# A change to a kernel

A Trainium2 kernel in raw Bass. Each change is traced through the code before it is run; then its result is given, and at the end why.

## The inputs

From the reference program:

~~~python
kernel_name = 'mk_xattn_seq_d1_seqx_r2_0a49e6'
~~~

The reference program's inputs, by name, type and shape:

~~~text
x: float32 [8, 1024, 512]
ctx_1024: float32 [8, 64, 512]
L0_xattn_wq: float32 [512, 512]
L0_xattn_wk: float32 [512, 512]
L0_xattn_wv: float32 [512, 512]
L0_xattn_bq: float32 [512]
L0_xattn_bk: float32 [512]
L0_xattn_bv: float32 [512]
L0_xattn_wo: float32 [512, 512]
L0_xattn_bo: float32 [512]
L0_xattn_ln1_g: float32 [512]
L0_xattn_ln1_b: float32 [512]
L0_xattn_ln2_g: float32 [512]
L0_xattn_ln2_b: float32 [512]
L0_xattn_w1: float32 [512, 2048]
L0_xattn_b1: float32 [2048]
L0_xattn_w2: float32 [2048, 512]
L0_xattn_b2: float32 [512]
~~~

## The kernel

This version passes the check below. Parts that the changes do not touch are left out, as marked.

~~~python
from contextlib import ExitStack
import numpy as np
import concourse.bass as bass
from concourse import mybir
F32 = mybir.dt.float32
F16 = mybir.dt.float16
BF16 = mybir.dt.bfloat16
I32 = mybir.dt.int32
ALU = mybir.AluOpType
ACT = mybir.ActivationFunctionType
AX_X = mybir.AxisListType.X
AX_XY = mybir.AxisListType.XY
P = 128
D = 512
KT = D // P
HEADS = 16
HD = D // HEADS
GH = P // HD
BATCH = 8
SQ = 1024
SC = 64
NCTX = BATCH * SC
FF = 2048
NJ = FF // P
CHUNK = 512
TT = CHUNK // P
HALF = CHUNK // 2
NCHUNK = BATCH * SQ // CHUNK
NPAIR = HEADS // 2
EPS = 1e-5
MASKED = -(2.0 ** 120)
LN_SCALE = 2.0 ** 10
PROB_SCALE = 2.0 ** 14
# ... lines 34 to 51 stand in the diff
    eng.wait_ge(sem, value)
def cross_attention_block(nc, x, context, wq, wk, wv, bq, bk, bv, wo, bo,
                          ln1_g, ln1_b, ln2_g, ln2_b, w1, b1, w2, b2, out):
    x_tiles = x.rearrange("b (n p) d -> (b n) p d", p=P)
    out_tiles = out.rearrange("b (n p) d -> (b n) p d", p=P)
    ctx_rows = context.rearrange("b s d -> (b s) d").rearrange("(n p) d -> p n d", p=P)
    with ExitStack() as ctx:
# ... lines 59 to 62 left out
        wq_hi, wq_lo = (sb(n, [P, KT, D], F16) for n in ("wq_hi", "wq_lo"))
        wo_hi, wo_lo = (sb(n, [P, KT, D], F16) for n in ("wo_hi", "wo_lo"))
        w1_all = sb("w1_all", [P, 2 * KT * FF], F16)
        PIECE = KT * D
        w1_pairs = w1_all[:, :].rearrange("p (n a k m) -> p n a k m", n=FF // D, a=2, k=KT)
        w2_all = sb("w2_all", [P, 2 * NJ * D], F16)
        w2_pairs = w2_all[:, :].rearrange("p (k a n) -> p k a n", k=NJ, a=2)
        w2_hi, w2_lo = w2_pairs[:, :, 0], w2_pairs[:, :, 1]
        PIECE = KT * D
# ... lines 72 to 78 left out
        early = [w1_all[:, n * PIECE:(n + 1) * PIECE].rearrange("p (k n) -> p k n", k=KT) for n in range(6)]
        wk_hi, wk_lo, wv_hi, wv_lo, ctxT_hi, ctxT_lo = early
        early_f32 = w1_all[:, 6 * PIECE:].bitcast(F32)
        bv_row = early_f32[:, 0:D]
        kv_full = [early_f32[:, (1 + n) * D:(2 + n) * D] for n in range(2)]
        bias_rows_sb = w1_all[:, 0:2 * D].bitcast(F32)
        w2_raw = [w1_all[:, 2 * n * PIECE:2 * (n + 1) * PIECE].bitcast(F32).rearrange("p (k n) -> p k n", k=KT)
                  for n in range(FF // D // 2, FF // D)]
        ARENA = 39 * D
        arena = sb("arena", [P, ARENA], F32)
        used = [0]
        def carve(words):
            used[0] += words
            assert used[0] <= ARENA
            return arena[:, used[0] - words:used[0]]
        NG = 4
        q_full = [carve(CHUNK) for _ in range(2)]
        kblk = carve(KT * GH * SC).bitcast(F16).rearrange("p (a g h k) -> p a g h k", a=2, g=KT, h=GH)
# ... lines 97 to 104 stand in the diff
        g_pair = [carve(CHUNK).bitcast(F16).rearrange("p (a n) -> p a n", a=2) for _ in range(NG)]
        raw2_at = used[0]
        x1_b = carve(TT * D)
        hT_b = carve(KT * CHUNK)
        x1 = [v.rearrange("p (t n) -> p t n", t=TT) for v in (x1_a, x1_b)]
        hT = [v.bitcast(F16).rearrange("p (a k n) -> p a k n", a=2, k=KT) for v in (hT_a, hT_b)]
        def raw(at, n):
            return arena[:, at + n * PIECE:at + (n + 1) * PIECE].rearrange("p (k n) -> p k n", k=KT)
        ctx_raw, wk_raw, wv_raw, wq_raw, wo_raw = (raw(raw_at, n) for n in range(5))
        w2_raw += [raw(raw2_at, n) for n in range(2)]
        x_sb = sb("x_sb", [P, TT, D], F32)
        xhat = sb("xhat", [P, 2, D], F32)
        act_T = sb("act_T", [P, 2, KT, CHUNK], F16)
        aT_hi, aT_lo = act_T[:, 0], act_T[:, 1]
        qT = sb("qT", [P, 2, KT, CHUNK], F16)
        qT_hi, qT_lo = qT[:, 0], qT[:, 1]
        kT_sb = sb("kT_sb", [P, 2, KT, NCTX], F16)
        v_sb = sb("v_sb", [P, 2, BATCH, D], F16)
# ... lines 123 to 129 left out
        N1, N2 = FF // D, NJ // KT
        W2_ORDER = (2, 3, 0, 1)
        NV = 6 * KT + NJ
        vec_rows = sb("vec_rows", [NV, P], F32)
        cols = sb("cols", [P, NV], F32)
        BQ, BK, G1, B1LN, G2, B2LN, B1F = (KT * n for n in range(7))
        bqp = sb("bqp", [P, KT], F32)
        bkp = sb("bkp", [P, KT], F32)
        b1p = sb("b1p", [P, NJ], F32)
        gs1 = sb("gs1", [P, KT], F32)
        gs2 = sb("gs2", [P, KT], F32)
        MC, MK, MV, MBK, MBV, MQ, MG1, MBQ, M1, M2, MG2, MB1, MO = (*range(9), 8 + N1, 8 + N1 + N2, 9 + N1 + N2,
                                                                10 + N1 + N2)
        ROUNDS = (slice(MC, MQ), slice(MQ, M1), slice(M1, MO + 1))
        maxima = sb("maxima", [P, MO + 1], F32)
        gmax = sb("gmax", [P, MO + 1], F32)
        LC, LK, LV, LBK, LBV, LQ, LBQ, L1, L2, LO, LBG = range(11)
# ... lines 147 to 150 left out
        AC, AK, AV, SK, SV, CK, CV, AQ, SQ_, CQ, CE, A1, A2, AO, SG, C1, C2, CO = range(18)
# ... lines 152 to 157 left out
        smax = sb("smax", [P, TT, HEADS], F32)
        ssum = sb("ssum", [P, TT, HEADS], F32)
        rsum = sb("rsum", [P, TT, HEADS], F32)
        def col(n):
            return scales[:, n:n + 1]
# ... lines 163 to 169 stand in the diff
        w_loaded = [sem(f"w_loaded{n}") for n in range(NW)]
        W_K, W_V, W_Q, W_O, W_1, W_2 = 0, 1, 2, 3, 4, 8
        ctx_loaded = sem("ctx_loaded")
        vecs_loaded = sem("vecs_loaded")
        bv_loaded = sem("bv_loaded")
# ... lines 175 to 180 left out
        bias_rows_ps, bias_rows_set, biases_ps = ([sem(f"{n}{i}") for i in range(2)] for n in (
            "bias_rows_ps", "bias_rows_set", "biases_ps"))
        max_ready, gmax_ready, scales_ready = ([sem(f"{n}{i}") for i in range(3)] for n in (
            "max_ready", "gmax_ready", "scales_ready"))
# ... lines 185 to 201 left out
        (t_ps, q_ps, s_ps, z_ps, v_ps, o_ps, h_ps, ff1_done, ff2_done) = (sem(n) for n in (
            "t_ps", "q_ps", "s_ps", "z_ps", "v_ps", "o_ps", "h_ps", "ff1_done", "ff2_done"))
        t_hi, t_lo, q_out, q_hi, q_lo, s_max, s_sub, e_set, s_sum, s_rec, p_norm = (sem(n) for n in (
# ... lines 205 to 213 left out
        CONV_K = convert_pieces(wk_raw, lambda k: col(AK), wk_hi, wk_lo)
        CONV_V = convert_pieces(wv_raw, lambda k: col(AV), wv_hi, wv_lo)
        CONV_Q = convert_pieces(wq_raw, lambda k: gs1[:, k:k + 1], wq_hi, wq_lo)
        CONV_O = convert_pieces(wo_raw, lambda k: col(AO), wo_hi, wo_lo)
# ... lines 218 to 220 left out
        def convert_w2(n):
            conv_w2[n] = convert_pieces(w2_raw[n], lambda k: col(A2), w2_hi[:, n * KT:(n + 1) * KT],
# ... lines 223 to 228 left out
        def conversions_at(c, position):
            if isinstance(c, int) and c == 0:
                n = position - CONV_FROM
                return [CONV_Q + n] if 0 <= n < CONV_FIRST - CONV_Q else []
            if isinstance(c, int) and c == 1:
                n = [2 * position, 2 * position + 1] if position < 2 else [position + 2]
# ... lines 235 to 242 stand in the diff
            with eng.Fori(0, BATCH - 1 - loads) as i:
                slot(2 * i + 2, 0, True, True, i + 1)
                slot(2 * i + 3, 1, True, True, None)
            if loads:
                slot(NCHUNK - 2, 0, True, True, BATCH - 1)
# ... lines 248 to 251 left out
        def _(sp):
# ... lines 253 to 258 left out
            sp.dma_start(wk_raw, wk.rearrange("(k p) n -> p k n", p=P)).then_inc(w_loaded[W_K], 16)
            sp.dma_start(wv_raw, wv.rearrange("(k p) n -> p k n", p=P)).then_inc(w_loaded[W_V], 16)
            sp.dma_start(bv_row, bv.rearrange("(a n) -> a n", a=1).to_broadcast([P, D])).then_inc(bv_loaded, 16)
            sp.dma_start(wq_raw, wq.rearrange("(k p) n -> p k n", p=P)).then_inc(w_loaded[W_Q], 16)
            for t in range(TT):
                sp.dma_start(x_sb[:, t], x_tiles[t]).then_inc(x_loaded[t], 16)
            for v, dst in ((bo, bo_row[:, :]), (b2, b2_row[:, :])):
                sp.dma_start(dst, v.rearrange("(a n) -> a n", a=1).to_broadcast([P, D])).then_inc(rows_loaded, 16)
            sp.dma_start(wo_raw, wo.rearrange("(k p) n -> p k n", p=P)).then_inc(w_loaded[W_O], 16)
            for n in range(N1):
                sp.dma_start(w1_raw[n], w1[:, n * D:(n + 1) * D].rearrange("(k p) n -> p k n", p=P)
                             ).then_inc(w_loaded[W_1 + n], 16)
            def load_w2(n):
                sp.dma_start(w2_raw[n], w2[n * D:(n + 1) * D, :].rearrange("(k p) n -> p k n", p=P)
                             ).then_inc(w_loaded[W_2 + n], 16)
# ... lines 274 to 276 left out
            for a in range(2):
                for half in (slice(0, SC), slice(SC, P)):
                    sp.dma_start(v_sb[half, a, 1::2, :], v_sb[SC:P, a, 0::2, :]).then_inc(v_moved, 16)
# ... lines 280 to 282 left out
            for a in range(2):
                sp.dma_start(v_sb[SC:P, a, 0::2, :], v_sb[0:SC, a, 0::2, :]).then_inc(v_moved, 16)
            def slot(c, par, attn, ff, batch):
                if not isinstance(c, int) or c < NCHUNK - 1:
                    for t in range(TT):
                        sp.wait_ge(x1_set, 4 * c + t + 1)
                        sp.dma_start(x_sb[:, t], x_tiles[4 * c + (TT + t)]).then_inc(x_loaded[t], 16)
# ... lines 290 to 297 left out
        def _(pool):
# ... lines 299 to 303 left out
            nc.gpsimd.affine_select(out=causal[:, :, :], in_=causal[:, :, :], compare_op=ALU.is_ge, fill=MASKED,
                                    base=0, pattern=[[0, GH], [-1, SC]], channel_multiplier=1).then_inc(const_set, 1)
            def reduce_maxima(n):
                pool.wait_ge(max_ready[n], 1)
                nc.gpsimd.partition_all_reduce(gmax[:, ROUNDS[n]], maxima[:, ROUNDS[n]], P,
                                               bass.bass_isa.ReduceOp.max).then_inc(gmax_ready[n], 1)
# ... lines 310 to 318 left out
            def slot(c, par, attn, ff, batch):
                if not attn:
                    return
                first = isinstance(c, int) and c == 0
# ... lines 323 to 325 left out
                if batch is not None:
                    wait(pool, v_ps, 4 * c)
                    if first:
                        pool.wait_ge(kv_out, KT)
                    for a in range(2):
                        keys = kT_sb[:, a, :, bass.ds(batch * SC, SC)]
                        nc.gpsimd.tensor_tensor(
                            kblk[:, a], keys.unsqueeze(2).to_broadcast([P, KT, GH, SC]),
                            mask_k[:, :].unsqueeze(1).unsqueeze(3).to_broadcast([P, KT, GH, SC]),
                            ALU.mult).then_inc(blk_set, 1)
                    if first:
                        pool.wait_ge(v_moved, 6 * 16)
                    for a in range(2):
                        vals = v_sb[:, a, bass.ds(batch, 1), :].rearrange("p b (g n) -> p (b g) n", g=NPAIR)
                        nc.gpsimd.tensor_tensor(vblk[:, a], vals,
                                                mask_v[:, :].unsqueeze(1).to_broadcast([P, NPAIR, 2 * HD]),
                                                ALU.mult).then_inc(blk_set, 1)
                if first:
                    pool.wait_ge(rows_loaded, 2 * 16)
                for t in range(TT):
                    pool.wait_ge(ln_out, 8 * c + t + 1)
                    nc.gpsimd.tensor_tensor(x_sb[:, t], x_sb[:, t], bo_row[:, :], ALU.add).then_inc(xb_set, 1)
# ... lines 348 to 350 left out
                for t in range(TT):
                    pool.wait_ge(s_rec, 4 * c + t + 1)
                    pr = probs[t].rearrange("p (h k) -> p h k", k=SC)
                    nc.gpsimd.tensor_tensor(pr, pr, rsum[:, t, :].unsqueeze(2).to_broadcast([P, HEADS, SC]),
                                            ALU.mult).then_inc(p_norm, 1)
# ... lines 356 to 366 left out
        def _(act):
            def convert(n):
                src, scale, hi, lo = conversions[n]
                for piece in range(N2):
                    if n == conv_w2[piece] - KT:
                        act.wait_ge(conv_lo, conv_w1[piece])
                    if n == conv_w1[piece] - KT and piece >= N1 // 2:
                        act.wait_ge(conv_lo, conv_w2[piece - N1 // 2])
                nc.scalar.activation(hi, src, ACT.Copy, scale=scale).then_inc(conv_hi, 1)
            def magnitudes(n):
# ... lines 377 to 385 stand in the diff
            act.wait_ge(ctxT_ps, 1)
            act.wait_ge(scales_ready[0], 1)
            for k in range(KT):
                nc.scalar.activation(ctxT_hi[:, k], ctxT_banks[k], ACT.Copy, scale=col(AC)).then_inc(ctx_hi, 1)
                convert(k)
            bias_rows(0, P, q_full[0][:, 0:P])
            for n in range(CONV_K, CONV_V):
                convert(n)
            act.wait_ge(kv_scales_ready, 1)
            for m in range(KT):
                act.wait_ge(kv_ps, m + 1)
                if m >= 2:
# ... lines 398 to 406 stand in the diff
                    if kind == "H" and t == 0 and isinstance(c, int) and c == 1:
                        act.wait_ge(conv_lo, len(conversions))
                    done, into, hi = (t_ps, t_hi, aT_hi) if kind == "T" else (h_ps, h_hi, hT[par][:, 0])
                    act.wait_ge(done, 4 * c + t + 1)
                    nc.scalar.activation(hi[:, :, t * P:(t + 1) * P], bank.rearrange("p (k n) -> p k n", k=KT),
                                         ACT.Copy).then_inc(into, 1)
                elif kind == "Q":
                    act.wait_ge(q_ps, 4 * c + t + 1)
                    wait(act, q_lo, 4 * c + (t - 1))
# ... lines 416 to 424 stand in the diff
                    for a in range(2):
# ... lines 426 to 432 stand in the diff
                    nc.scalar.activation(
                        aT_hi[:, 2 * (t % 2):2 * (t % 2) + 2, (t // 2) * HALF:(t // 2 + 1) * HALF],
                        bank.rearrange("p (m n) -> p m n", m=2), ACT.Copy, scale=1.0 / PROB_SCALE
                    ).then_inc(v_hi, 1)
            for t in range(TT):
                step(0, 0, "T", t)
# ... lines 439 to 445 stand in the diff
                        act.wait_ge(scales_ready[2], 1)
                    if ff and g < NJ:
                        act.wait_ge(ff1_done, NJ * c + (g + 1 - NJ))
                        if g >= 2:
                            act.wait_ge(g_lo, NJ * c + (g - 1 - NJ))
                        else:
                            wait(act, g_lo, NJ * c + (-NJ))
                        nc.scalar.activation(gelu_full[g % 2], ff1_ps[:, g % 2, :], ACT.Gelu,
                                             bias=b1p[:, g:g + 1], scale=col(C1)).then_inc(g_full, 1)
                    for position in (2 * g, 2 * g + 1):
                        if attn:
                            for kind, t in plan(c, position):
                                step(c, par, kind, t)
                        for n in conversions_at(c, position):
                            convert(n)
                        if first and position in SUMS:
                            magnitudes(SUMS[position])
            slots(act, slot)
        @block.vector
        def _(dve):
            links = [0]
            def link(ins):
                links[0] += 1
                ins.then_inc(chain, 1)
                dve.wait_ge(chain, links[0])
# ... lines 471 to 475 left out
            for h in range(GH):
                last = nc.vector.memset(mask_k[HD * h:HD * (h + 1), h:h + 1], 1.0)
            last.then_inc(const_dve, 1)
            for r in range(2):
                last = nc.vector.memset(mask_v[SC * r:SC * (r + 1), HD * r:HD * (r + 1)], 1.0)
            last.then_inc(const_dve, 1)
# ... lines 482 to 490 left out
            def norm_apply(c, n, src):
                dve.wait_ge(ln_rstd, 8 * c + n + 1)
                k = n % TT
                if n < 2:
                    wait(dve, h_ps, 4 * c + (n - 1))
                elif n < TT:
                    dve.wait_ge(t_ps, 4 * c + (n - 1))
                elif k < 2:
                    dve.wait_ge(t_ps, 4 * c + (k + 3))
                else:
                    dve.wait_ge(h_ps, 4 * c + (k - 1))
                nc.vector.tensor_scalar(xhat[:, k % 2, :], src, mv[:, n, 0:1], rstd[:, n:n + 1],
                                        ALU.subtract, ALU.mult).then_inc(ln_out, 1)
            def low(lo, src, factor, hi, done):
                nc.vector.scalar_tensor_tensor(lo, src, factor, hi, ALU.mult, ALU.subtract).then_inc(done, 1)
            def convert(n):
                src, scale, hi, lo = conversions[n]
                dve.wait_ge(conv_hi, n + 1)
                low(lo, src, scale, hi, conv_lo)
            dve.wait_ge(cols_ps, 1)
            nc.vector.tensor_copy(cols[:, :], at_ps[:, 0, 0:NV]).then_inc(cols_set, 1)
            dve.wait_ge(cols_set, 1)
            def absmax(n, src, axis=AX_X, done=None):
                nc.vector.tensor_reduce(maxima[:, n:n + 1], src, axis, ALU.max, apply_absolute_value=True
                                        ).then_inc(done or chain, 1)
                links[0] += done is None
# ... lines 517 to 521 left out
            dve.wait_ge(w_loaded[W_K], 16)
            absmax(MK, wk_raw, AX_XY)
            dve.wait_ge(w_loaded[W_V], 16)
# ... lines 525 to 527 left out
            def bounds(first, last=None):
                return bound[:, first:(first if last is None else last) + 1]
            def a(first, last=None):
                return power[:, first:(first if last is None else last) + 1]
            def r(first, last=None):
                return inverse[:, first:(first if last is None else last) + 1]
            def gm(first, last=None):
                return gmax[:, first:(first if last is None else last) + 1]
            def sc(first, last=None):
                return scales[:, first:(first if last is None else last) + 1]
            def times(out, *terms):
                src, *rest = terms
                if len(rest) == 1:
                    link(nc.vector.tensor_scalar(out, src, rest[0], None, ALU.mult))
                else:
                    link(nc.vector.tensor_scalar(out, src, rest[0], rest[1], ALU.mult, ALU.mult))
            def powers(first, last):
                link(nc.vector.tensor_scalar(a(first, last).bitcast(I32), bounds(first, last).bitcast(I32),
                                             0x7F800000, None, ALU.bitwise_and))
                link(nc.vector.reciprocal(r(first, last), a(first, last)))
            dve.wait_ge(gmax_ready[0], 1)
            link(nc.vector.tensor_scalar(bounds(LC, LV), gm(MC, MV), TINY, None, ALU.max))
            times(tmp[:, :], bounds(LK, LV), bounds(LC), float(D))
            link(nc.vector.tensor_tensor(bounds(LBK, LBV), tmp[:, :], gm(MBK, MBV), ALU.add))
            powers(LC, LBV)
            nc.vector.tensor_scalar(sc(AC, AV), r(LC, LV), 2.0 ** 13, None, ALU.mult).then_inc(scales_ready[0], 1)
            dve.wait_ge(scales_ready[0], 1)
            times(sc(SK, SV), r(LBK, LBV), 2.0 ** 14)
            times(tmp[:, :], r(LBK, LBV), a(LC), 2.0 ** -12)
            link(nc.vector.tensor_tensor(sc(CK, CV), tmp[:, :], a(LK, LV), ALU.mult))
            times(bv_row, bv_row, col(SV))
            nc.vector.tensor_scalar(bkp[:, :], cols[:, BK:BK + KT], col(SK), None, ALU.mult
                                    ).then_inc(kv_scales_ready, 1)
            for k in range(KT):
# ... lines 562 to 590 stand in the diff
            def feed_forward_bias():
                dve.wait_ge(biases_ps[1], 1)
                link(nc.vector.tensor_tensor(
                    b1p[:, :].rearrange("p (n b) -> p b n", b=KT),
                    bias_cols[1].rearrange("p (b n r) -> p b n r", b=KT, n=N1)[:, :, :, 0],
                    cols[:, B1F:B1F + NJ].rearrange("p (n b) -> p b n", b=KT), ALU.add))
                absmax(MB1, b1p[:, :], done=max_ready[2])
            def feed_forward_scales():
                dve.wait_ge(gmax_ready[2], 1)
                link(nc.vector.reduce_max(tmp[:, 0:1], gm(M1, M2 - 1), AX_X))
                link(nc.vector.reduce_max(bounds(L2), gm(M2, MG2 - 1), AX_X))
                link(nc.vector.tensor_copy(bounds(LO), gm(MO)))
                link(nc.vector.tensor_scalar(bounds(L2, LO), bounds(L2, LO), TINY, None, ALU.max))
                link(nc.vector.tensor_scalar(tmp[:, 0:1], tmp[:, 0:1], TINY, None, ALU.max))
                link(nc.vector.tensor_scalar(tmp[:, 1:2], gm(MG2), TINY, None, ALU.max))
                times(bounds(L1), tmp[:, 0:1], tmp[:, 1:2])
                link(nc.vector.scalar_tensor_tensor(bounds(LBG), bounds(L1), LN_BOUND, gm(MB1), ALU.mult, ALU.add))
                powers(L1, LBG)
                times(sc(A1, AO), r(L1, LO), 2.0 ** 13)
                times(gs2[:, :], cols[:, G2:G2 + KT], col(A1))
                times(sc(SG), r(LBG), 2.0 ** 14)
                times(sc(C1), a(L1), 2.0 ** -23)
                times(sc(C2), a(LBG), a(L2), 2.0 ** -27)
                nc.vector.tensor_scalar(sc(CO), a(LBV), a(LO), 2.0 ** -27, ALU.mult, ALU.mult
                                        ).then_inc(scales_ready[2], 1)
                dve.wait_ge(scales_ready[2], 1)
            def T_step(c, t):
                dve.wait_ge(t_hi, 4 * c + t + 1)
                rows = slice(t * P, (t + 1) * P)
                low(aT_lo[:, :, rows], at_ps[:, t % 2, :].rearrange("p (k n) -> p k n", k=KT), 1.0,
                    aT_hi[:, :, rows], t_lo)
                if t < 2:
                    norm_apply(c, t + 2, x_sb[:, t + 2])
            def pair_from(full, hi, lo):
                link(nc.vector.tensor_copy(hi, full))
                nc.vector.tensor_tensor(lo, full, hi, ALU.subtract).then_inc(kv_out, 1)
# ... lines 627 to 633 stand in the diff
                link(nc.vector.scalar_tensor_tensor(kv_full[0], ff1_ps[:, n % 2, :], col(CV), bv_row,
# ... lines 635 to 643 stand in the diff
                        work()
                for n in conversions_at(c, position):
                    convert(n)
            def slot(c, par, attn, ff, batch):
                if attn and not (isinstance(c, int) and c == 0):
                    for t in range(TT):
                        dve.wait_ge(x_loaded[t], 16 * (c + 1))
                        norm_stats(c, t, x_sb[:, t])
                    for t in range(2):
                        norm_apply(c, t, x_sb[:, t])
                def step(kind, t):
                    bank = at_ps[:, t % 2, :]
                    tiles = bank.rearrange("p (k n) -> p k n", k=KT)
                    if kind == "T":
                        T_step(c, t)
                    elif kind == "H":
                        dve.wait_ge(h_hi, 4 * c + t + 1)
                        rows = slice(t * P, (t + 1) * P)
                        low(hT[par][:, 1, :, rows], tiles, 1.0, hT[par][:, 0, :, rows], h_lo)
                        if t < 2:
                            norm_apply(c, TT + t + 2, x1[par][:, t + 2])
                    elif kind == "Q":
                        dve.wait_ge(q_out, 4 * c + t + 1)
                        nc.vector.tensor_copy(qT_hi[:, t], q_full[t % 2]).then_inc(q_hi, 1)
                        dve.wait_ge(q_hi, 4 * c + t + 1)
# ... lines 669 to 691 stand in the diff
                        cut = (slice(None), slice(2 * (t % 2), 2 * (t % 2) + 2),
                               slice((t // 2) * HALF, (t // 2 + 1) * HALF))
                        low(aT_lo[cut], bank.rearrange("p (m n) -> p m n", m=2), 1.0 / PROB_SCALE, aT_hi[cut], v_lo)
                    elif kind == "O":
                        dve.wait_ge(o_ps, 4 * c + t + 1)
                        dve.wait_ge(xb_set, 4 * c + t + 1)
                        wait(dve, out_stored[t], 16 * c + (-16))
                        nc.vector.scalar_tensor_tensor(x1[par][:, t], bank, col(CO), x_sb[:, t],
                                                       ALU.mult, ALU.add).then_inc(x1_set, 1)
                        dve.wait_ge(x1_set, 4 * c + t + 1)
                        norm_stats(c, TT + t, x1[par][:, t])
                        if t in (1, 2):
                            norm_apply(c, TT + t - 1, x1[par][:, t - 1])
                for g in range(GROUPS):
                    if attn:
                        for kind, t in plan(c, 2 * g):
                            step(kind, t)
# ... lines 709 to 730 left out
        def _(pe):
            def triple(out_ap, pairs):
                last, n = None, 3 * len(pairs)
                i = 0
                for (s_hi, s_lo), (m_hi, m_lo) in pairs:
                    for s, m in ((s_hi, m_hi), (s_hi, m_lo), (s_lo, m_hi)):
                        last = nc.tensor.matmul(out_ap, s, m, start=(i == 0), stop=(i == n - 1))
# ... lines 738 to 741 left out
            nc.tensor.transpose(at_ps[:, 0, 0:NV], vec_rows[:, :], ident[0:NV, 0:NV]).then_inc(cols_ps, 1)
            pe.wait_ge(ctx_loaded, 16)
            for k in range(KT):
                for n in range(KT):
                    last = nc.tensor.transpose(ff2_ps[:, k, n * P:(n + 1) * P], ctx_raw[:, n, k * P:(k + 1) * P],
                                               ident[:, :])
            last.then_inc(ctxT_ps, 1)
            def bias_rows(n, ln_b, weight):
                quarter = P // KT
                for k in range(KT):
                    for m in range(KT):
                        w = weight(k, m)
                        last = nc.tensor.matmul(bias_bank[n][m * quarter:(m + 1) * quarter, 0:w.shape[-1]],
                                                cols[:, ln_b + k:ln_b + k + 1].to_broadcast([P, quarter]), w,
                                                start=(k == 0), stop=(k == KT - 1))
                last.then_inc(bias_rows_ps[n], 1)
            def bias_columns(n, width, rows):
                pe.wait_ge(bias_rows_set[n], 1)
                for b in range(width // P):
                    last = nc.tensor.transpose(bias_cols[n][:, b * P:(b + 1) * P], rows[:, b * P:(b + 1) * P], ident[:, :])
                last.then_inc(biases_ps[n], 1)
            pe.wait_ge(cols_set, 1)
            pe.wait_ge(w_loaded[W_Q], 16)
            bias_rows(0, B1LN, lambda k, m: wq_raw[:, k, m * P:(m + 1) * P])
# ... lines 766 to 772 stand in the diff
                pe.wait_ge(ln_out, 8 * c + t + 1)
                if t < 2:
# ... lines 775 to 781 stand in the diff
                if m >= 2:
                    pe.wait_ge(k_full_set, m - 1)
                cut = slice(m * P, (m + 1) * P)
                triple(ff1_ps[:, m % 2, :], [((wk_hi[:, k, cut], wk_lo[:, k, cut]), (ctxT_hi[:, k], ctxT_lo[:, k]))
                                             for k in range(KT)]).then_inc(kv_ps, 1)
            pe.wait_ge(conv_lo, CONV_V)
            for n in range(KT):
# ... lines 789 to 792 left out
                cut = slice(n * P, (n + 1) * P)
                triple(ff1_ps[:, n % 2, :], [((ctxT_hi[:, k, cut], ctxT_lo[:, k, cut]), (wv_hi[:, k], wv_lo[:, k]))
                                             for k in range(KT)]).then_inc(kv_ps, 1)
                T_step(0, n)
            pe.wait_ge(conv_lo, CONV_Q)
            pe.wait_ge(const_set, 2)
            pe.wait_ge(const_dve, 3)
            def slot(c, par, attn, ff, batch):
                def step(kind, t):
                    bank = at_ps[:, t % 2, :]
                    rows = slice(t * P, (t + 1) * P)
                    if kind == "T":
                        T_step(c, t)
                    elif kind == "Q":
                        if t == 0:
                            pe.wait_ge(t_lo, 4 * c + 4)
                        elif t >= 2:
                            pe.wait_ge(q_out, 4 * c + (t - 1))
                        triple(bank, [((wq_hi[:, k, rows], wq_lo[:, k, rows]), (aT_hi[:, k], aT_lo[:, k]))
                                      for k in range(KT)]).then_inc(q_ps, 1)
                    elif kind == "S":
                        if t == 0:
# ... lines 815 to 824 stand in the diff
                                nc.tensor.matmul(into, ident_bf[:, :], causal[:, :, :].rearrange("p h k -> p (h k)"),
                                                 start=True, stop=False)
                            for i, (s, m) in enumerate(((qT_hi, kh), (qT_hi, kl), (qT_lo, kh))):
                                last = nc.tensor.matmul(into, s[:, g, rows], m, start=(i == 0 and not masked),
                                                        stop=(i == 2))
# ... lines 830 to 841 stand in the diff
                            pe.wait_ge(blk_set, 4 * batch + 4)
                        for i in range(2):
                            m = 2 * (t % 2) + i
                            for n, (s, mv_) in enumerate(((0, pT_hi), (0, pT_lo), (1, pT_hi))):
                                for e in range(2):
                                    last = nc.tensor.matmul(
                                        at_ps[SC * e:SC * (e + 1), t % 2, i * HALF:(i + 1) * HALF],
                                        vblk[:, s, 2 * m + e], mv_[:, 2 * m + e], start=(n == 0), stop=(n == 2))
                        last.then_inc(v_ps, 1)
                    elif kind == "O":
                        if t == 0:
                            if isinstance(c, int) and c == 0:
                                pe.wait_ge(conv_lo, CONV_O)
                            pe.wait_ge(v_lo, 4 * c + 4)
                        elif t >= 2:
                            pe.wait_ge(x1_set, 4 * c + (t - 1))
                        triple(bank, [((aT_hi[:, k, rows], aT_lo[:, k, rows]), (wo_hi[:, k], wo_lo[:, k]))
                                      for k in range(KT)]).then_inc(o_ps, 1)
                    elif kind == "H":
                        pe.wait_ge(ln_out, 8 * c + (TT + t + 1))
                        if t < 2:
# ... lines 863 to 877 stand in the diff
                            pe.wait_ge(conv_lo, conv_w1[g // KT])
                        if g == 0:
                            pe.wait_ge(h_lo, 4 * c)
                        if g >= 2:
                            pe.wait_ge(g_full, NJ * c + (g - 1 - NJ))
                        else:
                            wait(pe, g_full, NJ * c + (-NJ))
                        cut = slice(g % KT * P, (g % KT + 1) * P)
                        triple(ff1_ps[:, g % 2, :], [((w1_pairs[:, g // KT, 0, k, cut], w1_pairs[:, g // KT, 1, k, cut]), (old[:, 0, k], old[:, 1, k]))
                                                     for k in range(KT)]).then_inc(ff1_done, 1)
                    if attn:
                        for kind, t in plan(c, 2 * g):
                            step(kind, t)
                    if ff and g >= LAG:
                        j = g - LAG
                        pe.wait_ge(g_lo, NJ * c + (j + 1 - NJ))
                        if j == 0:
                            wait(pe, out_set, 4 * c + (-TT))
# ... lines 896 to 898 left out
                        for t in range(TT):
                            rows = slice(t * P, (t + 1) * P)
                            for i, (s, m) in enumerate(((0, w2_hi), (0, w2_lo), (1, w2_hi))):
                                last = nc.tensor.matmul(ff2_ps[:, t, :], pair[:, s, rows], m[:, j],
                                                        start=(j == 0 and i == 0), stop=(j == NJ - 1 and i == 2))
                            if j == NJ - 1:
                                last.then_inc(ff2_done, 1)
# ... lines 906 to 924 left out
~~~

## The check

Each version is built for the chip and then run in the instruction-level simulator with its race detector on. The run must end, and the outputs must be finite and agree with the reference within bounds. A version can fail by a data race, a semaphore race, a deadlock, NaN or inf, wrong values, a read of memory that it has not written, or a refusal by the build. The simulator fills memory that was never written with NaN and refuses most reads of bytes that still belong to an earlier tile. The race detector takes semaphore waits and drains, with what follows from them, as order. Queue order serves between TensorE's matmuls and transposes, except in the row-tile case below; on another engine it does not order a compute instruction's write after an earlier compute instruction's read, whatever the distance. It also counts as data races, when nothing orders them, two engines on one PSUM bank and 32-partition quadrant, reads included; two matmuls from different row tiles of one tiling mode into one bank and quadrant; and two Pool instructions in which different Q7 cores both read or both write the same 16 partitions, the cores being counted from each operand's start partition. A wait on an engine's compute instruction covers its earlier compute instructions. Most reads of SBUF or PSUM bytes last written under another tensor's name are refused, padding included.

## Change 1, to the kernel above

~~~diff
--- before.py
+++ after.py
@@ -34,18 +34,29 @@
 LN_BOUND = D
 LAG = 2
 TINY = 1e-18
-CONV_FROM = 20
 GROUPS = NJ + LAG
 PLAN = {
     2: [("T", 0)], 3: [("T", 1)], 4: [("T", 2)], 5: [("T", 3)],
     6: [("Q", 0)], 7: [("Q", 1)], 8: [("Q", 2)], 9: [("Q", 3)],
     10: [("S", 0)], 12: [("S", 1)], 13: [("S", 2)], 15: [("S", 3)],
-    16: [("E", 0)],
+    16: [("E", 0), ("E", 1), ("E", 2), ("E", 3)],
     19: [("Z", 0)], 20: [("Z", 1)], 21: [("V", 0), ("V", 1)],
     22: [("Z", 2)], 23: [("Z", 3)], 24: [("V", 2), ("V", 3)],
     25: [("O", 0)], 26: [("O", 1)], 27: [("O", 2)], 28: [("O", 3)],
     30: [("H", 0)], 31: [("H", 1)], 32: [("H", 2)], 33: [("H", 3)],
 }
+PLAN_FIRST = {
+    0: [("Q", 0)], 1: [("Q", 1)], 2: [("Q", 2)], 3: [("Q", 3)],
+    4: [("S", 0)], 5: [("S", 1)], 6: [("E", 0)], 7: [("S", 2)], 8: [("E", 1)], 9: [("S", 3)],
+    10: [("E", 2)], 11: [("E", 3)],
+    12: [("Z", 0)], 13: [("Z", 1)], 14: [("V", 0), ("V", 1)],
+    15: [("Z", 2)], 16: [("Z", 3)], 17: [("V", 2), ("V", 3)],
+    18: [("O", 0)], 19: [("O", 1)], 20: [("O", 2)], 21: [("O", 3)],
+    22: [("H", 0)], 23: [("H", 1)], 24: [("H", 2)], 25: [("H", 3)],
+}
+BIAS_ROWS_AT, BIAS_COLUMNS_AT = 4, 6
+SCALES_AT = 11
+CONV_FROM = 12
 def wait(eng, sem, value):
     if isinstance(value, int) and value <= 0:
         return
@@ -97,8 +108,10 @@
         vblk = carve(D).bitcast(F16).rearrange("p (a g n) -> p a g n", a=2, g=NPAIR)
         raw_at = used[0]
         probs = [carve(HEADS * SC) for _ in range(TT)]
-        pT = carve(NPAIR * HALF).bitcast(F16).rearrange("p (a g n) -> p a g n", a=2, g=NPAIR)
+        pT_words = carve(NPAIR * HALF)
+        pT = pT_words.bitcast(F16).rearrange("p (a g n) -> p a g n", a=2, g=NPAIR)
         pT_hi, pT_lo = pT[:, 0], pT[:, 1]
+        unused = pT_words[:, 0:PIECE // 2].bitcast(BF16)
         x1_a = carve(TT * D)
         hT_a = carve(KT * CHUNK)
         gelu_full = [carve(CHUNK) for _ in range(2)]
@@ -163,7 +176,6 @@
         ff2_ps = ctx.enter_context(nc.psum_tensor("ff2_ps", [P, TT, D], F32))
         ff1_ps = ctx.enter_context(nc.psum_tensor("ff1_ps", [P, 2, CHUNK], F32))
         at_ps = ctx.enter_context(nc.psum_tensor("at_ps", [P, 2, CHUNK], F32))
-        scores = at_ps[:, :, :].rearrange("p a (h k) -> p (a h) k", k=SC)
         bias_bank = (at_ps[:, 1, :], ff1_ps[:, 0, :])
         bias_cols = (at_ps[:, 0, :], ff1_ps[:, 1, :])
         NW = 12
@@ -235,8 +247,9 @@
                 return [CONV_FIRST + k for k in n if CONV_FIRST + k < len(conversions)]
             return []
         def plan(c, position):
-            return [(kind, t) for kind, t in PLAN.get(position, []) if not (isinstance(c, int) and c == 0 and kind == "T")]
-        BIAS_GROUP = 5
+            return (PLAN_FIRST if isinstance(c, int) and c == 0 else PLAN).get(position, [])
+        def halves(c, t):
+            return ff2_ps[:, 0:2, :] if isinstance(c, int) and c == 0 and t % 2 else at_ps[:, :, :]
         def slots(eng, slot, loads=False):
             slot(0, 0, True, False, 0)
             slot(1, 1, True, True, None)
@@ -377,9 +390,9 @@
                 act.wait_ge(w_loaded[n], 16)
                 wait(act, sums_ready, list(SUMS.values()).index(n))
                 src, column = (wo_raw, MO) if n == W_O else (w2_raw[n - W_2], M2 + n - W_2)
-                nc.scalar.activation(ff2_ps[:, :, :], src, ACT.Abs, accum_out=maxima[:, column:column + 1]
+                nc.scalar.activation(unused, src.rearrange("p k n -> p (k n)"), ACT.Abs, accum_out=maxima[:, column:column + 1]
                                      ).then_inc(sums_ready, 1)
-            SUMS = {5: W_O, 6: W_2 + W2_ORDER[0], 7: W_2 + W2_ORDER[1], 9: W_2 + W2_ORDER[2], 10: W_2 + W2_ORDER[3]}
+            SUMS = {0: W_O, 1: W_2 + W2_ORDER[0], 2: W_2 + W2_ORDER[1], 3: W_2 + W2_ORDER[2], 4: W_2 + W2_ORDER[3]}
             def bias_rows(n, width, into):
                 act.wait_ge(bias_rows_ps[n], 1)
                 nc.scalar.activation(into, bias_bank[n][:, 0:width], ACT.Copy).then_inc(bias_rows_set[n], 1)
@@ -398,9 +411,9 @@
                     act.wait_ge(kv_out, m - 1)
                 nc.scalar.activation(kv_full[m % 2], ff1_ps[:, m % 2, :], ACT.Identity,
                                      bias=bkp[:, m:m + 1], scale=col(CK)).then_inc(k_full_set, 1)
-                if m == 0:
-                    act.wait_ge(scales_ready[1], 1)
-                convert(CONV_V + m)
+            act.wait_ge(scales_ready[1], 1)
+            for n in range(CONV_V, CONV_Q):
+                convert(n)
             def step(c, par, kind, t):
                 bank = at_ps[:, t % 2, :]
                 if kind in "TH":
@@ -416,9 +429,8 @@
                     nc.scalar.activation(q_full[t % 2], bank, ACT.Identity, bias=bqp[:, t:t + 1],
                                          scale=col(CQ)).then_inc(q_out, 1)
                 elif kind == "E":
-                    for u in range(TT):
-                        act.wait_ge(s_sub, 4 * c + u + 1)
-                        nc.scalar.activation(probs[u], probs[u], ACT.Exp, scale=col(CE)).then_inc(e_set, 1)
+                    act.wait_ge(s_sub, 4 * c + t + 1)
+                    nc.scalar.activation(probs[t], probs[t], ACT.Exp, scale=col(CE)).then_inc(e_set, 1)
                 elif kind == "Z":
                     if t % 2 == 0:
                         wait(act, v_ps, 4 * c + t)
@@ -426,7 +438,7 @@
                         act.wait_ge(z_ps, 8 * c + 2 * t + a + 1)
                         nc.scalar.activation(
                             pT_hi[:, a * KT:(a + 1) * KT, (t % 2) * P:(t % 2 + 1) * P],
-                            at_ps[:, a, :].rearrange("p (k n) -> p k n", k=KT),
+                            halves(c, t)[:, a].rearrange("p (k n) -> p k n", k=KT),
                             ACT.Copy, scale=PROB_SCALE).then_inc(z_hi, 1)
                 elif kind == "V":
                     act.wait_ge(v_ps, 4 * c + t + 1)
@@ -439,7 +451,7 @@
             def slot(c, par, attn, ff, batch):
                 first = isinstance(c, int) and c == 0
                 for g in range(GROUPS):
-                    if first and g == BIAS_GROUP:
+                    if first and 2 * g == BIAS_ROWS_AT:
                         act.wait_ge(kv_out, 2 * KT)
                         bias_rows(1, D, bias_rows_sb)
                     if first and 2 * g == CONV_FROM:
@@ -562,29 +574,31 @@
                 dve.wait_ge(ctx_hi, k + 1)
                 low(ctxT_lo[:, k], ctxT_banks[k], col(AC), ctxT_hi[:, k], ctx_lo)
                 convert(k)
-            dve.wait_ge(w_loaded[W_Q], 16)
-            absmax(MQ, wq_raw, AX_XY)
-            dve.wait_ge(biases_ps[0], 1)
-            link(nc.vector.tensor_tensor(bqp[:, :], bias_cols[0][:, 0:P:P // KT], cols[:, BQ:BQ + KT], ALU.add))
-            absmax(MBQ, bqp[:, :], done=max_ready[1])
-            for t in range(TT):
+            for n in range(CONV_K, CONV_V):
+                convert(n)
+            def query_bias():
+                dve.wait_ge(w_loaded[W_Q], 16)
+                absmax(MQ, wq_raw, AX_XY)
+                dve.wait_ge(biases_ps[0], 1)
+                link(nc.vector.tensor_tensor(bqp[:, :], bias_cols[0][:, 0:P:P // KT], cols[:, BQ:BQ + KT], ALU.add))
+                absmax(MBQ, bqp[:, :], done=max_ready[1])
+            def first_stats(t):
                 dve.wait_ge(x_loaded[t], 16)
                 norm_stats(0, t, x_sb[:, t])
-            for n in range(CONV_K, CONV_V):
-                convert(n)
-            dve.wait_ge(gmax_ready[1], 1)
-            link(nc.vector.tensor_scalar(gm(MQ, MG1), gm(MQ, MG1), TINY, None, ALU.max))
-            times(bounds(LQ), gm(MQ), gm(MG1))
-            link(nc.vector.scalar_tensor_tensor(bounds(LBQ), bounds(LQ), LN_BOUND, gm(MBQ), ALU.mult, ALU.add))
-            powers(LQ, LBQ)
-            times(sc(AQ), r(LQ), 2.0 ** 13)
-            times(gs1[:, :], cols[:, G1:G1 + KT], col(AQ))
-            times(sc(SQ_), r(LBQ), 2.0 ** 14)
-            times(sc(CQ), r(LBQ), a(LQ), 2.0 ** -9)
-            times(sc(CE), a(LBQ), a(LBK), 2.0 ** -28 * float(HD) ** -0.5)
-            nc.vector.tensor_scalar(bqp[:, :], bqp[:, :], col(SQ_), None, ALU.mult).then_inc(scales_ready[1], 1)
-            for t in range(2):
-                norm_apply(0, t, x_sb[:, t])
+            def query_scales():
+                dve.wait_ge(gmax_ready[1], 1)
+                link(nc.vector.tensor_scalar(gm(MQ, MG1), gm(MQ, MG1), TINY, None, ALU.max))
+                times(bounds(LQ), gm(MQ), gm(MG1))
+                link(nc.vector.scalar_tensor_tensor(bounds(LBQ), bounds(LQ), LN_BOUND, gm(MBQ), ALU.mult, ALU.add))
+                powers(LQ, LBQ)
+                times(sc(AQ), r(LQ), 2.0 ** 13)
+                times(gs1[:, :], cols[:, G1:G1 + KT], col(AQ))
+                times(sc(SQ_), r(LBQ), 2.0 ** 14)
+                times(sc(CQ), r(LBQ), a(LQ), 2.0 ** -9)
+                times(sc(CE), a(LBQ), a(LBK), 2.0 ** -28 * float(HD) ** -0.5)
+                nc.vector.tensor_scalar(bqp[:, :], bqp[:, :], col(SQ_), None, ALU.mult).then_inc(scales_ready[1], 1)
+            beside_keys = [query_bias, lambda: (first_stats(0), first_stats(1)), query_scales,
+                           lambda: (first_stats(2), first_stats(3))]
             def feed_forward_maximum(n):
                 dve.wait_ge(w_loaded[W_1 + n], 16)
                 absmax(M1 + n, w1_raw[n], AX_XY)
@@ -627,7 +641,9 @@
             for m in range(KT):
                 dve.wait_ge(k_full_set, m + 1)
                 pair_from(kv_full[m % 2], kT_sb[:, 0, m], kT_sb[:, 1, m])
-                convert(CONV_V + m)
+                beside_keys[m]()
+            for t in range(2):
+                norm_apply(0, t, x_sb[:, t])
             for n in range(KT):
                 dve.wait_ge(kv_ps, KT + n + 1)
                 dve.wait_ge(kv_out, KT + n)
@@ -635,9 +651,10 @@
                                                     ALU.mult, ALU.add))
                 pair_from(kv_full[0], v_sb[:, 0, 2 * n], v_sb[:, 1, 2 * n])
                 T_step(0, n)
-            first_slot = {6 + n: [lambda n=n: feed_forward_maximum(n)] for n in range(N1)}
-            first_slot[2 * BIAS_GROUP + 2] = [feed_forward_bias]
-            first_slot[15] = [feed_forward_scales]
+                convert(CONV_V + n)
+            first_slot = {n: [lambda n=n: feed_forward_maximum(n)] for n in range(N1)}
+            first_slot[BIAS_COLUMNS_AT] = [feed_forward_bias]
+            first_slot[SCALES_AT] = [feed_forward_scales]
             def aside(c, position):
                 if isinstance(c, int) and c == 0:
                     for work in first_slot.get(position, []):
@@ -669,23 +686,23 @@
                         nc.vector.tensor_tensor(qT_lo[:, t], q_full[t % 2], qT_hi[:, t], ALU.subtract).then_inc(q_lo, 1)
                     elif kind == "S":
                         dve.wait_ge(s_ps, 4 * c + t + 1)
+                        scores = halves(c, t).rearrange("p a (h k) -> p (a h) k", k=SC)
                         nc.vector.tensor_reduce(smax[:, t, :], scores, AX_X, ALU.max).then_inc(s_max, 1)
                         dve.wait_ge(s_max, 4 * c + t + 1)
                         nc.vector.tensor_tensor(probs[t].rearrange("p (h k) -> p h k", k=SC), scores,
                                                 smax[:, t, :].unsqueeze(2).to_broadcast([P, HEADS, SC]),
                                                 ALU.subtract).then_inc(s_sub, 1)
                     elif kind == "E":
-                        for u in range(TT):
-                            dve.wait_ge(e_set, 4 * c + u + 1)
-                            nc.vector.reduce_sum(ssum[:, u, :], probs[u].rearrange("p (h k) -> p h k", k=SC), AX_X
-                                                 ).then_inc(s_sum, 1)
-                            dve.wait_ge(s_sum, 4 * c + u + 1)
-                            nc.vector.reciprocal(rsum[:, u, :], ssum[:, u, :]).then_inc(s_rec, 1)
+                        dve.wait_ge(e_set, 4 * c + t + 1)
+                        nc.vector.reduce_sum(ssum[:, t, :], probs[t].rearrange("p (h k) -> p h k", k=SC), AX_X
+                                             ).then_inc(s_sum, 1)
+                        dve.wait_ge(s_sum, 4 * c + t + 1)
+                        nc.vector.reciprocal(rsum[:, t, :], ssum[:, t, :]).then_inc(s_rec, 1)
                     elif kind == "Z":
                         for a in range(2):
                             dve.wait_ge(z_hi, 8 * c + 2 * t + a + 1)
                             cut = (slice(None), slice(a * KT, (a + 1) * KT), slice((t % 2) * P, (t % 2 + 1) * P))
-                            low(pT_lo[cut], at_ps[:, a, :].rearrange("p (k n) -> p k n", k=KT), PROB_SCALE,
+                            low(pT_lo[cut], halves(c, t)[:, a].rearrange("p (k n) -> p k n", k=KT), PROB_SCALE,
                                 pT_hi[cut], z_lo)
                     elif kind == "V":
                         dve.wait_ge(v_hi, 4 * c + t + 1)
@@ -766,7 +783,7 @@
             bias_columns(0, P, q_full[0])
             def transposes(source, bank, done):
                 for k in range(KT):
-                    last = nc.tensor.transpose(at_ps[:, bank, k * P:(k + 1) * P], source[:, k * P:(k + 1) * P],
+                    last = nc.tensor.transpose(bank[:, k * P:(k + 1) * P], source[:, k * P:(k + 1) * P],
                                                ident[:, :])
                 last.then_inc(done, 1)
             def T_step(c, t):
@@ -775,7 +792,7 @@
                     wait(pe, h_lo, 4 * c + (t - 1))
                 else:
                     pe.wait_ge(t_lo, 4 * c + (t - 1))
-                transposes(xhat[:, t % 2, :], t % 2, t_ps)
+                transposes(xhat[:, t % 2, :], at_ps[:, t % 2, :], t_ps)
             pe.wait_ge(ctx_lo, KT)
             pe.wait_ge(conv_lo, CONV_K)
             for m in range(KT):
@@ -815,10 +832,12 @@
                             pe.wait_ge(q_lo, 4 * c + 4)
                             if batch is not None:
                                 pe.wait_ge(blk_set, 4 * batch + 2)
+                        elif isinstance(c, int) and c == 0:
+                            wait(pe, s_sub, t - 1)
                         else:
                             pe.wait_ge(s_sub, 4 * c + t)
                         for g in range(KT):
-                            into = at_ps[:, g // 2, (g % 2) * GH * SC:(g % 2 + 1) * GH * SC]
+                            into = halves(c, t)[:, g // 2, (g % 2) * GH * SC:(g % 2 + 1) * GH * SC]
                             kh, kl = (kblk[:, a, g].rearrange("p h k -> p (h k)") for a in range(2))
                             masked = batch is not None and t == 0
                             if masked:
@@ -830,12 +849,15 @@
                         last.then_inc(s_ps, 1)
                     elif kind == "Z":
                         pe.wait_ge(p_norm, 4 * c + t + 1)
+                        first = isinstance(c, int) and c == 0
+                        if first and t == 0:
+                            pe.wait_ge(s_sub, TT)
                         for a in range(2):
                             if t == 2:
                                 pe.wait_ge(v_lo, 4 * c + a + 1)
-                            elif t % 2:
+                            elif t % 2 and not first:
                                 pe.wait_ge(z_lo, 8 * c + 2 * t + a - 1)
-                            transposes(probs[t][:, a * D:(a + 1) * D], a, z_ps)
+                            transposes(probs[t][:, a * D:(a + 1) * D], halves(c, t)[:, a], z_ps)
                     elif kind == "V":
                         pe.wait_ge(z_lo, 8 * c + 4 * (t // 2 + 1))
                         if batch is not None:
@@ -863,15 +885,15 @@
                             pe.wait_ge(x1_set, 4 * c + (t + 3))
                         else:
                             pe.wait_ge(h_lo, 4 * c + (t - 1))
-                        transposes(xhat[:, t % 2, :], t % 2, h_ps)
+                        transposes(xhat[:, t % 2, :], bank, h_ps)
                 old = hT[1 - par]
                 for g in range(GROUPS):
-                    if isinstance(c, int) and c == 0 and g == BIAS_GROUP:
+                    if isinstance(c, int) and c == 0 and 2 * g == BIAS_ROWS_AT:
                         for n in range(N1):
                             pe.wait_ge(w_loaded[W_1 + n], 16)
                         pe.wait_ge(kv_out, 2 * KT)
                         bias_rows(1, B2LN, lambda k, m: w1_raw[m][:, k])
-                    if isinstance(c, int) and c == 0 and g == BIAS_GROUP + 1:
+                    if isinstance(c, int) and c == 0 and 2 * g == BIAS_COLUMNS_AT:
                         bias_columns(1, D, bias_rows_sb)
                     if ff and g < NJ:
                         if g % KT == 0 and isinstance(c, int) and c == 1:
~~~

### Trace

1. Hunks in order.
 - Constants: `CONV_FROM` goes from 20 to 12, E is split per tile, and `PLAN_FIRST` serves slot 0.
 - Arena: `unused`, a BF16 view of the first half of the pT words.
 - The global `scores` goes. `halves(c, t)` picks `ff2_ps[:, 0:2]` for odd t in slot 0, else `at_ps`.
 - `magnitudes` writes `unused`, at positions 0 to 4.
 - ACT: Q-weight converts follow the K loop; E and Z are per tile or per half.
 - DVE: V converts precede the K loop, and `beside_keys` spreads query bias, statistics and scales over it. Q converts sit in the V loop and first-slot work comes earlier.
 - PE: transposes take a bank, S and Z have new waits, and bias work moves to positions 4 and 6.

2. Size and owner of `unused`. PIECE = 4*512 = 2048 words. `pT_words` is 8*256 = 2048 words, and its first 1024 words give 2048 BF16 elements, matching `src` flattened to 2048. From `raw_at`, probs takes 4096 words (ctx_raw, wk_raw), pT the next 2048 (wv_raw), x1_a is wq_raw and hT_a is wo_raw. So `unused` lies on wv_raw, not on the wo_raw or w2_raw being summed. The accumulator column stays fp32. The Trainium skill's activation-table page says the accumulator adds fp32 results, so a BF16 main output does not narrow the sum.

3. Is wv_raw still being read when `magnitudes(W_O)` writes at position 0? ACT reads it in converts 4..7 and DVE reads it in the same converts after `conv_hi`. DVE now runs `for n in range(CONV_K, CONV_V)` before the key loop, and `query_scales` increments `scales_ready[1]` later on DVE. ACT executes `act.wait_ge(scales_ready[1], 1)` before its Q converts, so both readers are ordered. The five sums chain through `wait(act, sums_ready, 0..4)`.

4. Is the later pT_hi write at Z(0), position 12, ordered after the last sum? At 2g == 12 ACT waits `scales_ready[2]` first. DVE's increment follows `gmax_ready[2]`, whose reduction consumes the sum columns. The Pool wait on `sums_ready` is left out and the diff does not change it. pT_lo occupies words 1024..2047, outside `unused`.

5. Startup cycle? DVE at m=0 waits `k_full_set` 1, then `biases_ps[0]`, which PE issues before its K loop from rows ACT copies before the V converts. At m=2 it waits `gmax_ready[1]`; `max_ready[1]` was raised at m=0. ACT at m=3 needs `kv_out` 2, given by m=0 and m=1. Only after the loop does ACT wait `scales_ready[1]`, set at m=2. DVE reaches `norm_apply(0,0)` after m=3, PE's T_step(0,0) waits `ln_out` 1, and V(0) needs `conv_lo` 8, already reached. DVE T_step(0,0) needs t_hi from ACT, after four Q converts that wait on no later DVE work. No cycle.

6. Late read of `bias_cols[0]` in at_ps bank 0: PE's next write is T_step(0,0), after `ln_out` 1, which DVE issues after `query_bias`. Bank 1 was read by ACT before `bias_rows_set[0]`, which PE waited for. The new lambdas run in trace order, so `links` counts correctly; `link` after `absmax(MQ)` waits for both increments. gs1 and AQ are written before `scales_ready[1]`, so both engines' Q converts see them. PE waits `conv_lo` CONV_Q before the slots.

7. PSUM in slot 0, scores. S(0) writes at_ps after `q_lo` 4. S(1) writes ff2 banks 0 and 1 with `wait(pe, s_sub, 0)`, a skip: is anyone reading them? Their last users are the context conversions, and PE waited `ctx_lo` 4; each DVE read followed ACT's `ctx_hi`. The old sums no longer write ff2. S(2) waits s_sub 1, freeing at_ps; S(3) waits s_sub 2, freeing ff2. The maximum reads precede the subtractions on DVE.

8. PSUM in slot 0, transposes. Z(0) waits `s_sub` 4, so both sets are free. Z(1) takes ff2 with no z_lo wait; nobody has used it since S(3). V(0) waits z_lo 4, which covers Z(0) and Z(1) readers; ACT's z_hi precedes each z_lo. Z(2) waits v_lo 1 for bank 0 and 2 for bank 1. Z(3) writes ff2, last read by Z(1), closed by the z_lo 4 at V(0). V(2) waits z_lo 8. In slot 1 the first ff2 accumulation has a skipped `out_set` wait, but that same z_lo 8 already ordered the last slot 0 readers. No two engines meet on a bank here.

9. Q, O and H still use at_ps: Q(0) after t_lo 4, O(0) after v_lo 4, and H on the same bank as before. Other slots get at_ps from `halves` for every t and keep the waits `s_sub` 4c+t and `z_lo`.

10. Pool against the new order. Blocks for S(0) are made before anything that needs `max_ready[2]`: already in the old plan DVE did S(0) at 10 and the bias at 12, so the reduction could not precede `kblk`. Likewise scales at 15 preceded E at 16, so the reduction precedes p_norm. Now DVE gives `max_ready[2]` at 6 and needs `gmax_ready[2]` at 11; sums end at 4. Pool's additions need ln_out up to 4, already issued. p_norm(0) may be late, but nothing before Z(0) at 12 needs it. Waiting at 11 is safe even if E(3) is on either side of it.

11. Bias work. PE at position 4 waits w1 loads and `kv_out` 8, then writes ff1 bank 0; V readers are finished. ACT copies at position 4, into the old wk_hi words whose PE reads ended before `kv_out` 8. PE columns at 6 go to ff1 bank 1, read by DVE at 6. Before its copy ACT waits for w2_raw[0] at position 3; those loads follow SP work whose hidden gates are unchanged, and no printed gate needs position 4.

12. Conversions from 12: ACT and DVE share the list, and scales come at 11. O pieces take 12..15, before O(0) at 18, where PE also waits `conv_lo` CONV_O. x1_a over wq_raw is written after o_ps; hT_a over wo_raw after h_ps; both follow that wait. `CONV_FIRST` is left out; a longer slot 0 list still passes through the `conv_lo` guards in `convert`. The w1 piece 0 write over `bias_rows_sb` follows `scales_ready[2]`, hence `biases_ps[1]`.

13. Split E: `s_sub` t+1, `e_set` t+1 and `s_rec` t+1 match each tile. E(0) at 6 follows S(0) at 4, and E(3) at 11 follows S(3) at 9. The four-item entry at 16 keeps the old sequence.

14. The forecast is a pass. The riskiest new access is the odd-tile scores in ff2_ps with a skipped wait at S(1), closed by `pe.wait_ge(ctx_lo, KT)`; next is `unused` over wv_raw, closed by ACT's `scales_ready[1]` wait. Residual doubt rests on left-out Pool and SP gates.

Verdict before the run: it passes the check (chance of passing: 83 in 100).

### Result

The version passed the check.

## Why change 1 passed

A near version deadlocked:

~~~text
DeadlockException: Deadlock detected!
simulate(): machine quiescent with 37 timeline(s) still parked — deadlock:
  core 0 I-1415: parked on SemWait { wait: SyncWait { sync_type: semaphore, id: 142, ant_name: Some("conv_hi"), wait_mode: sem_ge_imm, wait_value: Some(9), wait_reg: None }, receive_overhead_ns: 7 }
  core 0 I-2817: parked on SemWait { wait: SyncWait { sync_type: semaphore, id: 146, ant_name: Some("kv_out"), wait_mode: sem_ge_imm, wait_value: Some(6), wait_reg: None }, receive_overhead_ns: 29 }
[cut]
~~~

From that version to this one:

~~~diff
--- before.py
+++ after.py
@@ -412,4 +412,7 @@
                 nc.scalar.activation(kv_full[m % 2], ff1_ps[:, m % 2, :], ACT.Identity,
                                      bias=bkp[:, m:m + 1], scale=col(CK)).then_inc(k_full_set, 1)
+            act.wait_ge(scales_ready[1], 1)
+            for n in range(CONV_V, CONV_Q):
+                convert(n)
             def step(c, par, kind, t):
                 bank = at_ps[:, t % 2, :]
~~~

The easiest break was the hand-off of the query-weight conversions. DVE now runs `convert(CONV_V + n)` in its value loop, and each call waits `conv_hi` at n + 1. ACT's old `convert(CONV_V + m)` in its key loop is gone. ACT supplies these increments through `for n in range(CONV_V, CONV_Q): convert(n)`, behind `act.wait_ge(scales_ready[1], 1)`.

DVE sets that semaphore in `query_scales` at m = 2 of its key loop. Its earlier key outputs already release ACT's m = 3, so no cycle forms.

The near version lacks exactly these three lines. After conversions 0 to 7, `conv_hi` stands at 8. DVE's first query conversion is n = 8 and waits for 9, as the message prints. By then `kv_out` is 5: four key pairs and the first value pair. The other printed wait wants 6. Its owner is not named; likely it is PE, in lines left out.

The same wait also orders ACT's later writes of `unused` after DVE's reads of `wv_raw` in conversions 4 to 7. It is not the only order there: ACT's key loop already waits `kv_out` at m - 1 for m >= 2, and DVE raises `kv_out` only after conversions 4 to 7. The deciding rule comes from the code and message: a wait needs all its increments issued. The skill pages' account of unsatisfiable semaphore waits as a cause of hangs agrees.

On a chip. No chip run of this version is shown, and a pass in the simulator leaves that open.

The trace in hindsight. The forecast was right. Step 5 decided it: it placed the four query conversions on ACT after `scales_ready[1]`, and found DVE's signal at m = 2 ahead of them. It did not count `conv_hi` as 8 before those conversions and 12 after, which is the count that the near version fails. Step 3 closed the reuse of `wv_raw` through the same wait.

Steps 4, 10, 11 and 12 leaned on left-out Pool, SP or `CONV_FIRST` lines; the pass settles, for the simulator only, that those gates hold. It also agrees with steps 7 and 8 on the `ff2_ps` halves.

To carry over. When paired conversions are moved between loops on two engines, check that each index the consumer waits for is still issued by the producer, and that the producer's own wait is met by work ahead of the consumer's first wait.
